# A change to a kernel

A Trainium2 kernel in raw Bass. Each change is traced through the code before it is run; then its result is given, and at the end why.

## The inputs

From the reference program:

~~~python
kernel_name = 'mk_xattn_ffn_d2_seqx_r4_0936c1'
~~~

The reference program's inputs, by name, type and shape:

~~~text
x: float32 [4, 512, 512]
ctx_2048: float32 [4, 1601, 512]
mask_BxS2_ik0: int32 [4, 1601]
L0_xattn_wq: float32 [512, 512]
L0_xattn_bq: float32 [512]
L0_xattn_wkv: float32 [1024, 512]
L0_xattn_bkv: float32 [1024]
L0_xattn_wp: float32 [512, 512]
L0_xattn_bp: float32 [512]
L0_ffn_W1: float32 [2048, 512]
L0_ffn_W2: float32 [512, 2048]
L1_xattn_Wq: float32 [512, 512]
L1_xattn_bq: float32 [512]
L1_xattn_Wk: float32 [512, 512]
L1_xattn_bk: float32 [512]
L1_xattn_Wv: float32 [512, 512]
L1_xattn_bv: float32 [512]
L1_xattn_Wo: float32 [512, 512]
L1_xattn_bo: float32 [512]
L1_xattn_ln_gamma: float32 [512]
L1_xattn_ln_beta: float32 [512]
L1_xattn_residual_scale: float32 []
L1_ffn_W_up: float32 [512, 512]
L1_ffn_W_down: float32 [512, 512]
L1_ffn_W_gate: float32 [8, 512]
L1_ffn_W_expert: float32 [512, 512]
~~~

## The kernel

This version passes the check below. Parts that the changes do not touch are left out, as marked.

~~~python
import math
from contextlib import ExitStack
from itertools import chain
import concourse.bass as bass
from concourse import mybir
F32 = mybir.dt.float32
F32R = mybir.dt.float32r
BF16 = mybir.dt.bfloat16
I32 = mybir.dt.int32
ALU = mybir.AluOpType
ACT = mybir.ActivationFunctionType
AX = mybir.AxisListType
# ... lines 13 to 19 left out
UNITS = B * NG
# ... lines 21 to 30 left out
class Banks:
    def __init__(self, slots):
        self.slots, self.at, self.where = slots, -1, {}
        self.free, self.taken, self.turn = {s: None for s in slots}, {s: 0 for s in slots}, 0
    def take(self, key, among=None):
        self.turn += 1
        self.at = min(among or self.slots, key=lambda s: self.taken[s])
        self.taken[self.at] = self.turn
# ... lines 39 to 101 left out
def build(nc, a, out):
    with ExitStack() as stack:
# ... lines 104 to 108 left out
        def same_place(sbuf, first, second):
            with ExitStack() as brief:
                one = allocator(brief)(*first)
            two = sbuf(*second)
            return one, two
# ... lines 114 to 166 left out
        def norm_on_dve(own, nm, rows, normed, turn, done, counted=None):
# ... lines 168 to 178 left out
            V.wait_ge(nm.root_ready, turn + 1)
# ... lines 180 to 218 left out
        def root_on_pool(nm, turn):
            G.wait_ge(nm.var_ready, turn + 1)
# ... lines 221 to 293 left out
        def kv_and_q_projection(context, rows, next_k, next_q, win_max):
            with ExitStack() as scope:
# ... lines 296 to 389 left out
                def pe_program():
# ... lines 391 to 425 left out
                    def q_of(b):
# ... lines 427 to 435 left out
                        for k in range(KT):
                            slot, free = q_banks.take(("turn", b, k))
# ... lines 438 to 524 left out
                def act_program():
# ... lines 526 to 564 left out
                    def q_of(b):
# ... lines 566 to 578 left out
                        for k in range(KT):
                            A.wait_ge(turned_ps, KT * job(b) + k + 1)
                            A.activation(xq_t[:, k, :], bank(q_banks.where["turn", b, k]),
# ... lines 582 to 885 left out
                            for g in range(NG):
                                u, s = k_turn(b, n, g), k_turn(b, n, g) % 2
                                for _ in range(len(KCH) - 1):
                                    next(side, None)
                                    next(more, None)
                                    if n or g:
                                        next(beside, None)
                                Y.wait_ge(k_hi_done, k_index(b, n, g, 3) + 1)
                                store(k_hi[n][b * NG + g], kt_hi[s][:], k_stored[s])
                                Y.wait_ge(evicted, tile_index(b, n, g * len(KCH) + 3) + 1)
                                store(k_lo[n][b * NG + g], kt_lo[s][:], k_stored[s])
                                if b + 1 < B and n == 0:
                                    Y.wait_ge(ctx_lo_done, split_index(b, g, len(KCH) - 1) + 1)
                                    load(raw[g][:], a["ctx_t"][b + 1][g * P:(g + 1) * P, :], ctx_landed[g])
                                next(side, None)
                                next(more, None)
                                if n or g:
                                    next(beside, None)
                            for t, height in enumerate(TROWS):
                                v = v_index(b, n, t)
                                Y.wait_ge(evicted, tile_index(b, n, NG * len(KCH) + t) + 1)
                                store(v_rows[n][b][t * P:t * P + height, :], v_out[v % NV][0:height, :], v_stored[v % NV])
                                next(side, None)
                                next(more, None)
                                next(beside, None)
                        for _ in chain(side, more):
                            pass
                    for _ in beside:
                        pass
                    for s in range(2):
                        Y.wait_ge(k_stored[s], 32 * B * NG)
                    Y.wait_ge(q_stored, 32 * UNITS)
                    Y.wait_ge(wp_stored, 32)
                    Y.wait_ge(h_stored, 32 * len(halved))
                    Y.wait_ge(unit_1_landed, 16 * 6)
                pe_program()
                act_program()
                dve_program()
                pool_program()
                sp_program()
                close()
                return v_stored
        def attention_0(next_k, next_q, win_max, first, v_stored):
            NQ, NSLOT, NPROBS, LAG, CLOSE_AT, TURN_AT, WINDOWS = 3, 3, 8, 2, 4, 11, 3
            LAST_SUM, CODES_AT, ROWS_AT = 1, 3, 5
            with ExitStack() as scope:
                sbuf = allocator(scope)
                sem, close = opened("b")
                k_st = [*next_k, sbuf("k_st02", [P, HPG, TP], F32R)]
                q_st = [*next_q, sbuf("q_st02", [P, HPG, S], F32R)]
                v_st = [sbuf(f"v_st0{s}", [P, TT, P]) for s in range(2)]
                probs = [sbuf(f"probs0{i}", [P, HPG, S]) for i in range(NPROBS)]
                pooled = [sbuf(f"pooled0{i}", [P, HPG, S]) for i in range(2)]
                ones = sbuf("ones0", [P, DH])
                acc_sb, den_sb = sbuf("acc_sb0", [P, S]), sbuf("den_sb0", [P, S])
                rec = sbuf("rec0", [P, RT, HPG])
                o_sb = sbuf("o_sb0", [P, RT, P])
                max_pair = sbuf("max_pair", [P, RT, HPG, 2])
                max_cols = sbuf("max_cols", [P, RT, P])
                own = Chain(sem("dve_own"))
                set_up, rows_set = sem("set_up"), sem("rows_set")
                kq_landed = [sem(f"kq_landed{s}") for s in range(NSLOT)]
                v_landed = [sem(f"v_landed{s}") for s in range(2)]
                scored, exp_done = sem("scored"), sem("exp_done")
                tile_read, pool_added, summed = sem("tile_read"), sem("pool_added"), sem("summed")
                accumulated, acc_copied, den_copied = sem("accumulated"), sem("acc_copied"), sem("den_copied")
                closed_ps, o_done, o_stored = sem("closed_ps"), sem("o_done"), sem("o_stored")
                max_ps, max_done, columns = sem("max_ps"), sem("max_done"), sem("columns")
                turned_ps, turned = sem("turned_ps"), sem("turned")
                nm = Norm(sbuf, sem, "first")
                tables, o_landed, x_landed, row_max = sem("tables"), sem("o_landed"), sem("x_landed"), sem("row_max")
                o_coded, q_ps, q_turned = sem("o_coded"), sem("q_ps"), sem("q_turned")
                y_ps, y_done, normed = sem("y_ps"), sem("y_done"), sem("normed")
                score_banks, windows = Banks((0, 1, 7)), Banks((1, 2))
                window = lambda slot: psum[:, 2 * slot:2 * slot + 2, :]
                acc, den = bank(6), bank(7)
                def tile(u, t):
                    return u * TT + t
                def score(u, t, j):
                    return tile(u, t) * HPG + j
# ... lines 966 to 972 stand in the diff
                def windows_at(t):
                    return range(min(t * WINDOWS, HPG * RT * 2), min((t + 1) * WINDOWS, HPG * RT * 2))
                def pooled_tiles(u):
                    return 11 if u < UNITS - 1 else 7
                def kq_count(u):
                    return 32 * NQ * (u // NSLOT + (u % NSLOT == 2))
                def adds(u):
                    return sum(pooled_tiles(v) - 1 for v in range(u))
                def pool_reads(u, t):
                    return adds(u) + max(t, 1)
                def steps():
                    for i in range(UNITS * TT + LAG):
                        u, t = divmod(i, TT)
                        vu, vt = divmod(i - LAG, TT)
                        yield (u, t) if u < UNITS else None, (vu, vt) if vu >= 0 else None
                def pe_program():
                    def max_of(u, i):
                        s, (j, r, c) = u % NSLOT, window_of(i)
                        slot, free = windows.take(("max", u, i))
                        if free:
                            M.wait_ge(*free)
                        if i == 0 and u >= 2:
                            M.wait_ge(kq_landed[s], kq_count(u))
                        for w in range(2):
                            start = MCH[2 * c + w]
                            m = M.matmul(window(slot)[:, w, 0:MW], q_st[s][0:96, j, r * P:(r + 1) * P],
                                         k_st[s][0:96, j, start:start + MW], start=True, stop=True)
                        m.then_inc(max_ps, 1)
                        windows.freed_by(max_done, max_window(u, i) + 1)
                    def turn(u):
                        slot, free = windows.take(("turn", u))
                        if free:
                            M.wait_ge(*free)
                        M.wait_ge(columns, 2 * u)
                        for r in range(RT):
                            m = M.transpose(window(slot)[:, 0, r * P:(r + 1) * P], max_cols[:, r, :], ident[:])
                        m.then_inc(turned_ps, 1)
                        windows.freed_by(turned, 2 * u)
                    def closing(u):
                        slot, free = windows.take(("close", u))
                        M.wait_ge(*free)
                        M.wait_ge(den_copied, u + 1)
                        for w, src in enumerate((acc_sb, den_sb)):
                            for r in range(RT):
                                m = M.transpose(window(slot)[:, w, r * P:(r + 1) * P], src[:, r * P:(r + 1) * P],
                                                ident[:])
                        m.then_inc(closed_ps, 1)
                        windows.freed_by(o_done, u + 1)
                    def scores(u, t, j):
                        s, rows = u % NSLOT, TROWS[t]
                        slot, free = score_banks.take(("score", u, t, j), among=(0, 1, 7) if three_banks(u, t) else (0, 1))
                        if free:
                            M.wait_ge(*free)
                        if u == 1 and t == j == 0:
                            M.wait_ge(rows_set, 32)
                        if u and t == 0 and j % 2 == 0:
                            M.wait_ge(turned, 2 * (u - 1) + j // 2 + 1)
                        M.matmul(bank(slot)[0:rows, :], k_st[s][:, j, t * P:t * P + rows], q_st[s][:, j, :],
                                 start=True, stop=True).then_inc(scored, 1)
                        score_banks.freed_by(exp_done, score(u, t, j) + 1)
                    def values(u, t):
                        rows, pr = TROWS[t], probs[tile(u, t) % NPROBS]
                        if t == 0:
                            M.wait_ge(v_landed[u % 2], 32 * (u // 2 + 1))
                            if u:
                                M.wait_ge(acc_copied, u)
                        M.wait_ge(exp_done, score(u, t, HPG))
                        for j in range(HPG):
                            m = M.matmul(acc[j * DH:(j + 1) * DH, :], v_st[u % 2][0:rows, t, j * DH:(j + 1) * DH],
                                         pr[0:rows, j, :], start=(t == 0), stop=(t == TT - 1))
                        if t < pooled_tiles(u):
                            m.then_inc(tile_read, 1)
                            return
                        if t == TT - 1:
                            m.then_inc(accumulated, 1)
                        if t == pooled_tiles(u):
                            if u == 0:
                                M.wait_ge(set_up, 1)
                            _, free = score_banks.take(("sum", u), among=(7,))
                            M.wait_ge(*free)
                            score_banks.freed_by(den_copied, u + 1)
                        for j in range(HPG):
                            m = M.matmul(den[j * DH:(j + 1) * DH, :], ones[0:rows, :], pr[0:rows, j, :],
                                         start=(t == pooled_tiles(u)), stop=False)
                        m.then_inc(tile_read, 1)
                    def last_sum(u):
                        M.wait_ge(pool_added, adds(u + 1))
                        for j in range(HPG):
                            m = M.matmul(den[j * DH:(j + 1) * DH, :], ones[:], pooled[u % 2][:, j, :], start=False, stop=True)
                        m.then_inc(summed, 1)
                    def quantising():
                        for half in range(2):
                            windows.take(("quantised", half))
                            windows.freed_by(o_coded, 1)
                    def first_codes():
                        for half in range(2):
                            slot, free = windows.take(("codes", half))
                            M.wait_ge(*free)
                            for w in range(2):
                                m = transposes(window(slot)[:, w, :], first.cols, 2 * half + w)
                            m.then_inc(q_ps, 1)
                            windows.freed_by(q_turned, half + 1)
                    def first_projection():
                        for half in range(2):
                            slot, free = windows.take(("first", half))
                            M.wait_ge(*free)
                            if half == 0:
                                M.wait_ge(tables, 16 * 3)
                                M.wait_ge(q_turned, 2)
                            for w in range(2):
                                rows = slice((2 * half + w) * P, (2 * half + w + 1) * P)
                                m = products(window(slot)[:, w, :], [(first.oq_t[:, k, rows], first.wt[:, k, :])
                                                                     for k in range(KT)])
                            m.then_inc(y_ps, 1)
                            windows.freed_by(y_done, 2 * half + 2)
                    for now, behind in steps():
                        coming = [(now[0] + 1, i) for i in windows_at(now[1])] if now and now[0] + 1 < UNITS else []
                        if now:
                            scores(*now, 0)
                        if coming:
                            max_of(*coming[0])
                        if now:
                            scores(*now, 1)
                        if coming[1:]:
                            max_of(*coming[1])
                        if behind:
                            values(*behind)
# ... lines 1100 to 1114 stand in the diff
                                first_codes()
                            if now == (UNITS - 1, ROWS_AT):
                                first_projection()
                    last_sum(UNITS - 1)
                    closing(UNITS - 1)
                def act_program():
                    def exps(u, t):
                        rows, i = TROWS[t], tile(u, t)
                        if i >= NPROBS:
                            A.wait_ge(tile_read, i - NPROBS + 1)
                            pu, pt = divmod(i - NPROBS, TT)
                            if pt < pooled_tiles(pu):
                                A.wait_ge(pool_added, pool_reads(pu, pt))
                        for j in range(HPG):
                            A.wait_ge(scored, score(u, t, j) + 1)
                            A.activation(probs[i % NPROBS][0:rows, j, :],
                                         bank(score_banks.where["score", u, t, j])[0:rows, :], ACT.Exp,
                                         scale=1.0 / ROOT).then_inc(exp_done, 1)
                    def copy_acc(u):
                        A.wait_ge(accumulated, u + 1)
                        if u:
                            A.wait_ge(closed_ps, u)
                        A.activation(acc_sb[:], acc, ACT.Copy).then_inc(acc_copied, 1)
                    def copy_den(u):
                        A.wait_ge(summed, u + 1)
                        A.activation(den_sb[:], den, ACT.Copy).then_inc(den_copied, 1)
                    for now, behind in steps():
                        if now:
                            exps(*now)
                        if behind and behind[1] == TT - 1:
                            copy_acc(behind[0])
                        if behind and behind[1] == LAST_SUM and behind[0]:
                            copy_den(behind[0] - 1)
                    copy_den(UNITS - 1)
                def dve_program():
                    def max_of(u, i):
                        j, r, c = window_of(i)
                        V.wait_ge(max_ps, max_window(u, i) + 1)
                        V.tensor_reduce(win_max[:, r, j, c:c + 1], window(windows.where["max", u, i])[:, :, 0:MV],
                                        AX.XY, ALU.max).then_inc(max_done, 1)
                    def turn(u):
                        turn_on_dve(own, win_max, max_pair, max_cols, columns, (max_done, max_window(u + 1, 0)))
                    def spread(u):
                        V.wait_ge(turned_ps, u)
                        spread_on_dve(window(windows.where["turn", u])[:, 0, :], q_st[u % NSLOT], turned)
                    def closing(u):
                        ps = window(windows.where["close", u])
                        if u:
                            V.wait_ge(o_done, u)
                        V.wait_ge(closed_ps, u + 1)
                        s = own.after(V.reciprocal(rec[:], ps[:, 1, 0:S:DH].rearrange("p (r j) -> p r j", j=HPG)))
                        if u:
                            V.wait_ge(o_stored, 16 * u)
                        V.wait_ge(own.sem, s)
                        V.tensor_tensor(o_sb[:].rearrange("p r (j d) -> p (r j) d", d=DH),
                                        ps[:, 0, :].rearrange("p (n d) -> p n d", d=DH),
                                        rec[:].rearrange("p r j -> p (r j)").unsqueeze(2).to_broadcast([P, RT * HPG, DH]),
                                        ALU.mult).then_inc(o_done, 1)
                    def quantised(half):
                        return window(windows.where["quantised", half])
                    def first_maxima():
                        V.wait_ge(o_landed, 16)
                        V.wait_ge(max_done, max_window(UNITS, 0))
                        V.tensor_reduce(quantised(0)[:, 0, 0:RT], first.cols[:], AX.X, ALU.max,
                                        apply_absolute_value=True).then_inc(row_max, 1)
                    def quantise():
                        V.wait_ge(row_max, 1)
                        s = own.after(V.tensor_scalar(first.step[:], quantised(0)[:, 0, 0:RT], 1.0 / 127.0, 1e-8,
                                                      ALU.mult, ALU.max))
                        V.wait_ge(own.sem, s)
                        s = own.after(V.reciprocal(first.recip[:], first.step[:]))
                        V.wait_ge(turned, 2 * (UNITS - 1))
                        V.wait_ge(own.sem, s)
                        for r in range(RT):
                            s = own.after(V.tensor_scalar(quantised(r // 2)[:, r % 2, :], first.cols[:, r, :],
                                                          first.recip[:, r:r + 1], 127.0, ALU.mult, ALU.min))
                        for half in range(2):
                            V.wait_ge(own.sem, s)
                            s = own.after(V.tensor_scalar(quantised(half), quantised(half), -127.0, MAGIC,
                                                          ALU.max, ALU.add))
                        for half in range(2):
                            V.wait_ge(own.sem, s)
                            m = V.tensor_scalar(first.cols[:, 2 * half:2 * half + 2, :], quantised(half), MAGIC, None,
                                                ALU.subtract)
                        m.then_inc(o_coded, 1)
                    def first_codes():
                        for half in range(2):
                            V.wait_ge(q_ps, half + 1)
                            V.tensor_copy(first.oq_t[:, 2 * half:2 * half + 2, :],
                                          window(windows.where["codes", half])).then_inc(q_turned, 1)
                    def first_rows():
                        V.wait_ge(tables, 16 * 3)
                        V.wait_ge(x_landed, 16)
                        for r in range(RT):
                            if r % 2 == 0:
                                V.wait_ge(y_ps, r // 2 + 1)
                            y = window(windows.where["first", r // 2])[:, r % 2, :]
                            s = own.after(V.scalar_tensor_tensor(out=y, in0=y, scalar=first.step[:, r:r + 1],
                                                                 in1=first.w_row[:], op0=ALU.mult, op1=ALU.mult))
                            V.wait_ge(own.sem, s)
                            s = own.after(V.tensor_tensor(y, y, first.bp[:], ALU.add))
                            V.wait_ge(own.sem, s)
                            V.tensor_tensor(first.rows[:, r, :], y, first.rows[:, r, :], ALU.add).then_inc(y_done, 1)
                    s = own.after(V.memset(max_cols[:], 0.0))
# ... lines 1219 to 1229 stand in the diff
                            first_maxima()
                        if now and now[1] == TURN_AT and now[0] + 1 < UNITS:
                            spread(now[0] + 1)
                        if now == (UNITS - 2, TURN_AT):
                            quantise()
                        if now == (UNITS - 1, CODES_AT):
                            first_codes()
                        if now == (UNITS - 1, ROWS_AT):
                            first_rows()
                            V.wait_ge(y_done, RT)
                            for _ in norm_on_dve(own, nm, first.rows, first.cols, 0, normed):
                                pass
                    closing(UNITS - 1)
                def pool_program():
                    for u in range(UNITS):
                        for k in range(1, pooled_tiles(u)):
                            G.wait_ge(exp_done, score(u, k, HPG))
                            if k == 1:
                                if u >= 2:
                                    G.wait_ge(summed, u - 1)
                                before = probs[tile(u, 0) % NPROBS]
                            else:
                                G.wait_ge(pool_added, adds(u) + k - 1)
                                before = pooled[u % 2]
                            G.tensor_tensor(pooled[u % 2][:], before[:], probs[tile(u, k) % NPROBS][:],
                                            ALU.add).then_inc(pool_added, 1)
                    root_on_pool(nm, 0)
                def sp_program():
                    def load_kq(u):
                        s = u % NSLOT
                        for quarter in range(NQ):
                            rows = slice(quarter * DH, (quarter + 1) * DH)
                            load(k_st[s][rows, :, :], (k_hi, k_lo, k_hi)[quarter][0][u].rearrange("(j d) t -> d j t", d=DH),
                                 kq_landed[s])
                            load(q_st[s][rows, :, :], (q_hi, q_hi, q_lo)[quarter][0][u].rearrange("(j d) t -> d j t", d=DH),
                                 kq_landed[s])
                    def load_v(u):
                        v_src = v_rows[0][u // NG][:, (u % NG) * P:(u % NG + 1) * P]
                        load(v_st[u % 2][:, 0:TT - 1, :], v_src[0:(TT - 1) * P, :].rearrange("(t p) c -> p t c", p=P),
                             v_landed[u % 2])
                        load(v_st[u % 2][0:TROWS[-1], TT - 1, :], v_src[(TT - 1) * P:T, :], v_landed[u % 2])
                    def store_o(u):
                        Y.wait_ge(o_done, u + 1)
                        store(rows_of(o_rows_0, u // NG)[:, :, (u % NG) * P:(u % NG + 1) * P], o_sb[:], o_stored)
                    load_v(0)
                    load_v(1)
                    for s, v in enumerate(v_stored):
                        Y.wait_ge(v, 16 * len(range(s, B * 2 * TT, len(v_stored))))
                    for s in (1, 2):
                        load(k_st[s][96:128, :, :], k_st[0][96:128, :, :], rows_set)
                    for u in range(UNITS):
                        if u == 1:
                            clear_retired()
                        if u + 2 < UNITS:
                            if u + 2 >= NSLOT:
                                Y.wait_ge(scored, score(u, 0, 0))
                            load_kq(u + 2)
                        if u == UNITS - 2:
                            Y.wait_ge(scored, score(u, 0, 0))
                            load(first.cols[:], rows_of(o_rows_0, 0), o_landed)
                            load(first.rows[:], rows_of(x_in, 0), x_landed)
                            load(first.wt[:], wp_t_d, tables)
                            load(first.w_row[:], wp_row_d, tables)
                            load(first.bp[:], a["bp0"].partition_broadcast(P), tables)
                        if u:
                            if u + 1 < UNITS:
                                Y.wait_ge(accumulated, u)
                                load_v(u + 1)
                            store_o(u - 1)
                    store_o(UNITS - 1)
                pe_program()
                act_program()
                dve_program()
                pool_program()
                sp_program()
                close()
                return o_stored
        def ffn_0_and_q_projection_1(first, all_stored, early_k, x_hi, x_lo, v_view, mask_i, bound):
            with ExitStack() as scope:
                sbuf = allocator(scope)
# ... lines 1310 to 1562 left out
                def dve_program():
                    def projected(b):
                        now = rows[b % 2]
# ... lines 1566 to 1571 left out
                        for r in range(RT):
# ... lines 1573 to 1584 left out
                            V.tensor_tensor(now[:, r, :], now[:, r, :], y[r % 2][:], ALU.add).then_inc(y_done, 1)
# ... lines 1586 to 1588 left out
                        yield from norm_on_dve(own, nm, now, cols, b - 1, normed)
# ... lines 1590 to 1797 left out
        def attention_1(k_st, q_st, early_v, bound, cols, acc_sb, den_sb, carried, last, probs_at_end, beta, rows_given):
            n, NQ, NSLOT = 1, 4, 3
            POOLED = [0, 1, 3, 4, 6, 7, 9, 10]
            FIRST_SUM, W, NPROBS = 2, 2, 6
# ... lines 1802 to 1806 left out
            with ExitStack() as scope:
# ... lines 1808 to 1834 left out
                def pooled_tiles(u):
                    return POOLED if u < UNITS - 1 else POOLED[:-4]
                def adds(u):
                    return sum(len(pooled_tiles(v)) - 1 for v in range(u))
                def pool_reads(u, t):
                    return adds(u) + max(pooled_tiles(u).index(t), 1)
# ... lines 1841 to 1848 left out
                def values(u, t):
# ... lines 1850 to 1858 left out
                    if t in pooled_tiles(u):
# ... lines 1860 to 1862 left out
                def sums(u, t):
                    if t not in pooled_tiles(u):
# ... lines 1865 to 1940 left out
                def dve_program():
                    def clip(u, t, half):
# ... lines 1943 to 1946 left out
                        if half == 0 and i >= NPROBS:
                            V.wait_ge(tile_read, i - NPROBS + 1)
                            pu, pt = divmod(i - NPROBS, TT)
                            if pt in pooled_tiles(pu):
# ... lines 1951 to 1969 left out
                def pool_program():
                    for u in range(UNITS):
                        for k in range(1, len(pooled_tiles(u))):
                            t = pooled_tiles(u)[k]
# ... lines 1974 to 2550 left out
~~~

## The check

Each version is built for the chip and then run in the instruction-level simulator with its race detector on. The run must end, and the outputs must be finite and agree with the reference within bounds. A version can fail by a data race, a semaphore race, a deadlock, NaN or inf, wrong values, a read of memory that it has not written, or a refusal by the build. The simulator fills memory that was never written with NaN and refuses most reads of bytes that still belong to an earlier tile.

## Change 1, to the kernel above

~~~diff
--- before.py
+++ after.py
@@ -966,7 +966,7 @@
                 def max_window(u, i):
                     return (u - 1) * HPG * RT * 2 + i
                 def three_banks(u, t):
-                    return 5 <= t < pooled_tiles(u) + LAG
+                    return 3 <= t < pooled_tiles(u) + LAG
                 def window_of(i):
                     j, rest = divmod(i, RT * 2)
                     return j, rest // 2, rest % 2
@@ -1100,15 +1100,15 @@
                             if behind[1] == LAST_SUM and behind[0]:
                                 last_sum(behind[0] - 1)
                         if now:
+                            if now[1] == CLOSE_AT and now[0]:
+                                closing(now[0] - 1)
+                            if now[1] == TURN_AT and now[0] + 1 < UNITS:
+                                turn(now[0] + 1)
                             scores(*now, 2)
                         if coming[2:]:
                             max_of(*coming[2])
                         if now:
                             scores(*now, 3)
-                            if now[1] == CLOSE_AT and now[0]:
-                                closing(now[0] - 1)
-                            if now[1] == TURN_AT and now[0] + 1 < UNITS:
-                                turn(now[0] + 1)
                             if now == (UNITS - 2, TURN_AT):
                                 quantising()
                             if now == (UNITS - 1, CODES_AT):
@@ -1219,11 +1219,13 @@
                     V.memset(ones[:], 1.0).then_inc(set_up, 1)
                     V.wait_ge(own.sem, s)
                     for now, behind in steps():
-                        if now and now[0] + 1 < UNITS:
-                            for i in windows_at(now[1]):
-                                max_of(now[0] + 1, i)
+                        coming = [(now[0] + 1, i) for i in windows_at(now[1])] if now and now[0] + 1 < UNITS else []
+                        for one in coming[:2]:
+                            max_of(*one)
                         if now and now[1] == CLOSE_AT and now[0]:
                             closing(now[0] - 1)
+                        for one in coming[2:]:
+                            max_of(*one)
                         if now and now[1] == TURN_AT - 1 and now[0] + 1 < UNITS:
                             turn(now[0] + 1)
                         if now == (UNITS - 2, TURN_AT - 1):
~~~

### Trace

1. The hunks, in order:
   - Hunk 1: `three_banks(u, t)` opens at t = 3 instead of 5. It sets which scores may take bank 7, shared with `den`, and so which waits `scores` emits.
   - Hunk 2 (PE): `closing` and `turn` move from after `scores(*now, 3)` to before `scores(*now, 2)`. This touches `windows` (slots 1 and 2, banks 2 to 5), `closed_ps`, `turned_ps`, `den_copied` and `columns`.
   - Hunk 3 (DVE): the maxima split into `coming[:2]`, then `closing`, then `coming[2:]`. This touches `max_done` and `o_done`.

2. Constants: NPROBS = 8, LAG = 2, CLOSE_AT = 4, TURN_AT = 11, WINDOWS = 3, LAST_SUM = 1. `behind` is two tiles back, so at now = (u, 3) it is (u, 1). There `last_sum(u - 1)` is emitted, after `values(u, 1)`. At (u, 4) `closing(u - 1)` follows.

3. Bank 7, unit 0. `scores(0, 3, 0)` may now take among (0, 1, 7). Bank 7 has taken = 0, so it is chosen with no earlier user. Its matmul writes and ACT reads; the bank is then freed by `exp_done`. The window ends at t < 11 + 2 = 13. At behind = (0, 11), `score_banks.take(("sum", u), among=(7,))` waits on the last exp that read bank 7, then records `score_banks.freed_by(den_copied, u + 1)`, which for unit 0 is `den_copied` >= 1. The early opening is harmless in unit 0.

4. Is bank 7 chosen in unit 1 at t = 3? After the "sum" take of unit 0, every score until (1, 3) uses `among` (0, 1). At (1, 0), (1, 1) and (1, 2) alone there are twelve such takes, raising `taken` of both 0 and 1 above bank 7's turn. The rule is `min(among or self.slots, key=lambda s: self.taken[s])`, so `scores(1, 3, 0)` gets slot 7. The rest of `take` is left out, but its callers unpack `slot, free` and pass `free` to a wait. The recorded pair is `(den_copied, 1)`.

5. Who raises `den_copied` to 1? ACT does, in `copy_den(0)`, which first does `A.wait_ge(summed, u + 1)`, that is `summed` >= 1. Only PE's `last_sum(0)` increments `summed`. PE's emission at now = (1, 3) is `scores(1, 3, 0)`, `max_of`, `scores(1, 3, 1)`, `max_of`, `values(1, 1)`, `last_sum(0)`. PE therefore stands at the wait for `den_copied` >= 1, in front of the matmuls that lead to it. Matmuls start in program order and the sequencer takes its instructions in order, so `last_sum(0)` cannot pass that wait.

6. Could ACT get there another way? In program order ACT does `exps(1, 3)` before `copy_den(0)`. `exps(1, 3)` waits on `scored` for score (1, 3, 0), which PE has not issued. ACT is stopped too, and even past that point `summed` would still be 0. The tail `copy_den(UNITS - 1)` comes later still. The cycle closes on every schedule.

7. Did the old code avoid this? With 5 <= t, bank 7 was first taken at (1, 5), after `last_sum(0)` at (1, 3) and also after `closing(0)` at (1, 4), which itself waits for `den_copied`. The boundary lies just past (1, 3, 1): tile 3 as a whole is too early.

8. Hunk 2, window order. At t = 4, PE takes `coming[0]`, `coming[1]`, close, `coming[2]`. DVE serves `coming[:2]`, closing, `coming[2:]`. Both orders match. `closing(0)` would need `den_copied` >= 1, which ACT does in step (1, 3) without any score of tile 4, so moving it ahead of `scores(·, 2)` adds no cycle of its own.

9. `turn` at t = 11: `windows_at(11)` is range(32, 32) if HPG·RT·2 is 32, thus empty. DVE's `turn` at TURN_AT - 1 raises `columns` after the maxima of tile 10. PE's earlier place needs nothing from `scores(·, 2)`. `spread` on DVE still follows at tile 11.

10. DVE `closing` waits `o_stored` >= 16·u for u > 0, which SP's `store_o` supplies after an earlier `o_done`; the third maximum is later on both engines. No data race arises here: `max_done` and `o_done` still free the slots.

11. Weighing: hunks 2 and 3 hold together. Hunk 1 makes PE wait at score (1, 3, 0) for a copy whose input PE issues several instructions later. This is certain and independent of timing, and nothing in unit 0 fails before it. The forecast is a deadlock in the second unit of the first attention.

Verdict before the run: it deadlocks (chance of passing: 3 in 100).

### Result

The version deadlocked.

~~~text
DeadlockException: Deadlock detected!
simulate(): machine quiescent with 57 timeline(s) still parked — deadlock:
  core 0 I-10875: parked on SemWait { wait: SyncWait { sync_type: semaphore, id: 170, ant_name: Some("b_scored"), wait_mode: sem_ge_imm, wait_value: Some(65), wait_reg: None }, receive_overhead_ns: 8 }
  core 0 I-12934: parked on SemWait { wait: SyncWait { sync_type: semaphore, id: 181, ant_name: Some("b_max_ps"), wait_mode: sem_ge_imm, wait_value: Some(42), wait_reg: None }, receive_overhead_ns: 7 }
[cut]
~~~

## Trying a fix

Step 5 already found this fault, and the message fits it: `b_scored` at 65 is score (1, 3, 0), and `b_max_ps` at 42 is the first maximum after it. `three_banks` must open only after `last_sum` at tile 3, so at tile 4.

~~~diff
--- before.py
+++ after.py
@@ -967,5 +967,5 @@
                     return (u - 1) * HPG * RT * 2 + i
                 def three_banks(u, t):
-                    return 3 <= t < pooled_tiles(u) + LAG
+                    return 4 <= t < pooled_tiles(u) + LAG
                 def window_of(i):
                     j, rest = divmod(i, RT * 2)
~~~

With tile 4 as the first, the wait for `den_copied` stands behind `last_sum` and all four scores of tile 3, so `copy_den` can run before any score of tile 4. The bank still opens one tile earlier than in the original. The moved `closing` and `turn` keep equal window orders on PE and DVE. The remaining risk is a fault of those moves, or in left-out lines, that the deadlock hid; it looks small. Chance of passing: 91 in 100.

The patched version passed the check.

The run confirms that opening `three_banks` at tile 4 ends the deadlock, with the moved `closing` and `turn` and the split maxima in place; the patched version was not run on a chip. The patch cures the fault. It gives up bank 7 for the scores of tile 3 and keeps those of tile 4, which the original did not have. No run tested the second or third hunk alone.

## Why change 1 failed

The rule comes from the code: a wait must not stand in program order ahead of the work that meets it. Once the sum take of the unit before has recorded `den_copied` as freeing bank 7, no score may take it until `last_sum` and all four scores of tile 3, which `exps` reads ahead of `copy_den`, have been emitted. In the original kernel `5 <= t` gave this protection. The cycle does not depend on timing, so a chip would hang too (not run).

The trace in hindsight. The forecast was right. Steps 4 to 6 decided it. Step 4 is false in "there are twelve such takes" after the sum take: that take falls inside step (1, 0), after scores (1, 0, 0) and (1, 0, 1), so ten follow; bank 7 is still the oldest. Step 7 is false in "The boundary lies just past (1, 3, 1)": scores (1, 3, 2) and (1, 3, 3) would deadlock too, because `exps(1, 3)` needs them before `copy_den(0)`; the boundary is the end of tile 3. Step 4 leaned on the left-out rest of `take` for the recorded pair, and the result bears that out. The pass of the patched version, which keeps the moved `closing` and `turn` and the split maxima, bears out steps 8 to 10 for the simulator.

To carry over. When a change lets a shared PSUM bank be taken earlier, find the event recorded as freeing it and check, on every engine in that chain, that the work raising it is emitted before the new wait, including the whole tile that the copying engine must finish first.
